# A change to a kernel

A Trainium2 kernel in raw Bass. Each change is traced through the code before it is run; then its result is given, and at the end why.

## The inputs

From the reference program:

~~~python
kernel_name = 'mk_adaln_d2_jaxref_r8_c1f089'
~~~

The reference program's inputs, by name, type and shape:

~~~text
L0_attn_x: float32 [4, 1024, 128]
L0_attn_Wq: float32 [128, 128]
L0_attn_Wk: float32 [128, 128]
L0_attn_Wv: float32 [128, 128]
L0_attn_Wo: float32 [128, 128]
L0_attn_bo: float32 [128]
L0_attn_rel_emb: float32 [32, 16]
L0_ffn_Wg: float32 [8, 128]
L0_ffn_W1: float32 [8, 256, 128]
L0_ffn_b1: float32 [8, 256]
L0_ffn_A1: float32 [8, 16, 128]
L0_ffn_B1: float32 [8, 256, 16]
L0_ffn_W2: float32 [8, 128, 256]
L0_ffn_b2: float32 [8, 128]
L0_ffn_A2: float32 [8, 16, 256]
L0_ffn_B2: float32 [8, 128, 16]
L0_ffn_W3: float32 [8, 256, 128]
L0_ffn_b3: float32 [8, 256]
L0_ffn_A3: float32 [8, 16, 128]
L0_ffn_B3: float32 [8, 256, 16]
L0_c: float32 [4, 128]
L0_wmod: float32 [128, 768]
L1_attn_Wq: float32 [128, 1024]
L1_attn_Wk: float32 [128, 1024]
L1_attn_Wv: float32 [128, 1024]
L1_attn_Wr: float32 [1024, 128]
L1_ffn_wqkv: float32 [2, 128, 1536]
L1_ffn_q_scale: float32 [2, 64]
L1_ffn_k_scale: float32 [2, 64]
L1_ffn_wo: float32 [2, 512, 128]
L1_ffn_ln_g: float32 [2, 128]
L1_ffn_ln_b: float32 [2, 128]
L1_ffn_w1: float32 [2, 128, 682]
L1_ffn_b1: float32 [2, 682]
L1_ffn_w2: float32 [2, 341, 128]
L1_ffn_b2: float32 [2, 128]
L1_c: float32 [4, 128]
L1_wmod: float32 [128, 768]
~~~

## The kernel

This version passes the check below. Parts that the changes do not touch are left out, as marked.

~~~python
import math
from contextlib import ExitStack
import numpy as np
import concourse.bass as bass
from concourse import mybir
F32 = mybir.dt.float32
F32R = mybir.dt.float32r
BF16 = mybir.dt.bfloat16
U32 = mybir.dt.uint32
ALU = mybir.AluOpType
ACT = mybir.ActivationFunctionType
AX = mybir.AxisListType.X
ds = bass.ds
P = 128
BATCH, SEQ, DIM = 4, 1024, 128
TOKENS = BATCH * SEQ
TILES = TOKENS // P
TB = SEQ // P
BANK = 512
HEADS = 16
PAIRS = BATCH * HEADS // 2
HI_BITS = 0xFFFFF000
BIG = 1e30
BUCKETS, MAX_DISTANCE = 32, 128
EXPERTS, HIDDEN, RANK = 8, 256, 16
LDEPTH, LHEADS, LDH, LWIN = 2, 8, 64, 64
INNER = LHEADS * LDH
LHID = int(DIM * 4 * 2 / 3)
EPS = 1e-5
def bias_selector():
    n = 255 - np.arange(384)
    exact = BUCKETS // 2
    pos = np.maximum(n, 1).astype(np.float32)
    large = exact + (np.log(pos / exact) / np.float32(math.log(MAX_DISTANCE / exact)) * (BUCKETS - exact)).astype(np.int32)
    bucket = np.where(n < exact, np.maximum(n, 0), np.minimum(large, BUCKETS - 1))
    sel = np.zeros((BUCKETS + 1, 384), np.float32)
    sel[bucket, np.arange(384)] = -1.0
    sel[BUCKETS - 1] += 1.0
    sel[:, n < 0] = 0.0
    sel[BUCKETS, n < 0] = BIG
    return sel
def rotary_tables():
    half = np.arange(0, LDH, 2, dtype=np.float32)
    inv = (1.0 / 10000.0 ** (half / LDH)).astype(np.float32)
# ... lines 45 to 47 left out
    base = ((half + 0.4 * LDH) / (1.4 * LDH)).astype(np.float32)
    power = ((t - SEQ // 2) / float(LWIN // 2)).astype(np.float32)
    s = (base[None, :] ** power[:, None]).astype(np.float32)
    s = np.concatenate([s, s], -1)
    sign = np.where(np.arange(LDH) < LDH // 2, -1.0, 1.0).astype(np.float32)
    c, n = np.cos(f), np.sin(f) * sign
    return np.stack([c * s, n * s, c / s, n / s]).astype(np.float32)
def band_mask():
    d = np.arange(P)[:, None] + P - np.arange(2 * P)[None, :]
    return np.where((d >= 0) & (d <= LWIN), 0.0, BIG).astype(np.float32)
class Chip:
    pass
def allocate(nc, ctx, g):
    def sb(name, shape, dt=F32):
        return ctx.enter_context(nc.sbuf_tensor(name, shape, dt))
    g.x = sb("x", [P, TILES, DIM])
    g.hT = sb("hT", [P, TOKENS])
    g.ident = sb("ident", [P, P])
    g.mod_cols = sb("mod_cols", [P, 2, 6, BATCH])
    g.gate_rows = sb("gate_rows", [P, 2, 2, BATCH, DIM])
    g.ps = ctx.enter_context(nc.psum_tensor("ps", [P, 8, BANK], F32))
# ... lines 69 to 74 left out
def setup(nc, g):
    stage_sems = []
    with ExitStack() as ctx:
        ctx.callback(give_back, nc, stage_sems)
        def sb(name, shape, dt=F32):
            return ctx.enter_context(nc.sbuf_tensor(name, shape, dt))
        def sem(name):
            return kept(nc, stage_sems, name)
        cT = sb("cT", [P, 2, BATCH])
        silu_c = sb("silu_c", [P, 2, BATCH])
# ... lines 85 to 97 left out
        loaded, bias_loaded, rel_one, silu_done, wide, mod_mm, mod_out, bias_out, stored, step = map(sem, (
            "set_loaded", "set_bias_loaded", "set_rel_one", "set_silu", "set_wide", "set_mod_mm",
            "set_mod_out", "set_bias_out", "set_stored", "set_step"))
        with nc.Block() as block:
            @block.sync
            def _(sp):
                sp.dma_start(cT[:], g.cT).then_inc(loaded, 16)
# ... lines 105 to 129 left out
            def _(pe):
# ... lines 131 to 134 left out
                for l in range(2):
                    for j in range(6):
                        col = (l * 6 + j) * BATCH
# ... lines 138 to 182 left out
def norm_modulate(nc, g, layer, which, add_ga_bo=False, shift=False):
    tag = f"n{layer}{which}_"
    stage_sems = []
    with ExitStack() as ctx:
        ctx.callback(give_back, nc, stage_sems)
        def sem(name):
            return kept(nc, stage_sems, tag + name)
# ... lines 190 to 196 left out
        held = sem("held")
        s_cols, c_cols = g.mod_cols[:, layer, 3 * which, :], g.mod_cols[:, layer, 3 * which + 1, :]
        with nc.Block() as block:
# ... lines 200 to 225 left out
            def _(act):
                with act.Fori(0, BATCH) as b:
# ... lines 228 to 230 left out
                    for half in range(2):
                        for rows in (TOP, LOW) if shift else (slice(0, P),):
                            dst = shifted(g.zA, rows, b, half * BANK, BANK) if shift else \
                                g.hT[:, ds(b * SEQ + half * BANK, BANK)]
                            last = act.activation(dst, g.ps[rows, half, :], ACT.Identity, bias=s_cols[rows, ds(b, 1)],
                                                  scale=c_cols[rows, ds(b, 1)])
# ... lines 237 to 247 left out
def split_project(nc, g):
    stage_sems = []
    with ExitStack() as ctx:
        ctx.callback(give_back, nc, stage_sems)
        def sb(name, shape, dt=F32):
            return ctx.enter_context(nc.sbuf_tensor(name, shape, dt))
        def sem(name):
            return kept(nc, stage_sems, name)
# ... lines 256 to 319 left out
        self.rows = 32 if layer == 0 else 64
# ... lines 321 to 346 left out
    def product(self, J, s):
        if s and s - 1 < self.steps(J - 1):
            return J - 1, s - 1
        if s == 0 and self.steps(J - 2) == 8:
            return J - 2, 7
        return None, None
# ... lines 353 to 372 left out
def settle(eng, sem):
    eng.sem_inc(sem, 1)
def turns(eng, plan, turn):
    last = plan.JOBS // 4 - 1
# ... lines 377 to 385 left out
def attention(nc, g, layer):
    plan = Plan(layer)
    tag = f"a{layer}_"
    rows = plan.rows
# ... lines 390 to 393 left out
    with ExitStack() as ctx:
        ctx.callback(give_back, nc, stage_sems)
        def sb(name, shape, dt=F32):
            return ctx.enter_context(nc.sbuf_tensor(tag + name, shape, dt))
        def sem(name):
            return kept(nc, stage_sems, tag + name)
# ... lines 400 to 413 left out
        probs = [sb(f"probs{n}", [P, 2, 4, SEQ]) for n in range(2)]
        turned = [[sb(f"turned{h}{n}", [P, BANK]) for n in range(2)] for h in range(2)]
        plain_min = sb("plain_min", [P, 16])
        row_min = sb("row_min", [P, 16])
        row_sum = sb("row_sum", [P, 2, 8])
        inv_sum = sb("inv_sum", [P, 8])
        inv_wide = sb("inv_wide", [P, 4, 2, 64])
        inv_rows = sb("inv_rows", [P, BANK])
        out_T = sb("out_T", [P, BANK])
# ... lines 423 to 426 left out
        scores_done = sem("scores_done")
        plain_done = sem("plain_done")
        min_done = sem("min_done")
        probs_done = sem("probs_done")
        turn_done = [sem(f"turn_done{h}") for h in range(2)]
        turned_out = [sem(f"turned_out{h}") for h in range(2)]
        product_done = sem("product_done")
        inv_done = sem("inv_done")
        wide_done = sem("wide_done")
        out_done = sem("out_done")
# ... lines 437 to 441 left out
            v_done = sem("v_done")
# ... lines 443 to 448 left out
            v_done = sem("v_done")
        cleared = sem("cleared")
        held = {e: sem("held_" + e) for e in ("dve", "pool", "sp")}
        def unit(u):
            return u // 2, u % 2
        with nc.Block() as block:
# ... lines 455 to 724 left out
            def _(act):
# ... lines 726 to 735 left out
                def turn(it, jj, J):
                    for s in range(8):
                        i, h = unit(s)
                        if 0 <= J - 1 < JOBS and s < plan.steps(J - 1):
                            wait(act, turn_done[1], it, jj, lambda J2: plan.step(J2 - 1) + s + 1)
                            wait(act, product_done, it, jj, lambda J2: plan.step(J2 - 1) + s - 1)
                            off = plan.first(J - 1, s)
                            act.activation(turned[1][s % 2][:, off:], turn_bank[1][:, off:], ACT.Copy)\
                               .then_inc(turned_out[1], 1)
                        if J < JOBS:
                            wait(act, min_done, it, jj, lambda J2: 8 * J2 + s + 1)
                            if s == 0:
                                wait(act, turn_done[1], it, jj, lambda J2: plan.step(J2 - 1))
                                wait(act, inv_done, it, jj, lambda J2: J2 - 1)
                            slot = 8 * (J % 2) + s
                            width = plan.width(J, i)
                            act.activation(probs[J % 2][:, h, i, 0:width], scores_bank(s)[:, 0:width], ACT.Exp,
                                           bias=row_min[:, slot:slot + 1], scale=-1.0,
                                           accum_out=row_sum[:, J % 2, s:s + 1]).then_inc(probs_done, 1)
                        for key in plan.items(J, s):
                            if key[0] == "prep" and key[2] >= 8:
                                wait(act, item_done, it, jj, lambda J2: plan.index["prep", J2 // 2 + 1, key[2]] + 1)
                                copy_v(it, jj, J, key)
                            if key[0] == "r":
                                wait(act, item_done, it, jj, lambda J2: plan.index["r", J2 - 1, 0] + 1)
                                wait(act, out_done, it, jj, lambda J2: J2 - 1)
                                act.activation(inv_rows[:], shared, ACT.Copy).then_inc(item_out, 1)
# ... lines 763 to 766 left out
def experts(nc, g):
# ... lines 768 to 770 left out
    with ExitStack() as ctx:
        ctx.callback(give_back, nc, stage_sems)
        def sb(name, shape, dt=F32):
            return ctx.enter_context(nc.sbuf_tensor("e_" + name, shape, dt))
        def sem(name):
            return kept(nc, stage_sems, "e_" + name)
# ... lines 777 to 784 left out
        b2 = sb("b2", [EXPERTS, DIM])
# ... lines 786 to 803 left out
        loaded, low_done, merged = sem("loaded"), sem("low_done"), sem("merged")
        logit_mm, logit_out, turn_done, route, exp_done, gate_turned, gate_out = map(sem, (
            "logit_mm", "logit_out", "turn_done", "route", "exp_done", "gate_turned", "gate_out"))
        merges = [("13", a, e) for a in range(2) for e in range(0, EXPERTS, 2)] + [("2", 0, e) for e in range(0, EXPERTS, 2)]
        with nc.Block() as block:
# ... lines 809 to 815 left out
            def _(pe):
# ... lines 817 to 827 left out
                for n, (kind, a, e) in enumerate(merges):
                    if n >= 4:
                        pe.wait_ge(merged, n - 3)
                    for j in range(2):
# ... lines 832 to 834 left out
                        else:
                            for m in range(2):
                                col = (2 * j + m) * DIM
# ... lines 838 to 860 left out
            def _(dve):
# ... lines 862 to 879 left out
                wide = [P, TILES, EXPERTS]
# ... lines 881 to 898 left out
        with nc.Block() as block:
# ... lines 900 to 936 left out
            def _(act):
                act.sem_inc(bias_out, 1)
                with act.Fori(0, CHUNKS) as c:
                    for i in range(EM):
                        act.wait_ge(up_done, c * EM + i + 1)
                        act.activation(silu[i % 2][:], g.ps[:, i % 2, :], ACT.Silu, bias=b13[:, 0, i // 2, i % 2:i % 2 + 1])\
                           .then_inc(silu_done, 1)
                        if i == 1:
                            act.wait_ge(bias_mm, c + 2)
                            act.wait_ge(gated_done, c + 1)
                            act.activation(acc[:].rearrange("p t d -> p (t d)"), g.ps[:, 6, :], ACT.Copy).then_inc(bias_out, 1)
            @block.vector
            def _(dve):
                dve.sem_inc(hidden_done, 2)
                dve.sem_inc(acc_done, 2)
                dve.sem_inc(gated_done, 1)
                def accumulate(c, e):
# ... lines 954 to 958 left out
                    for t in range(4):
                        last = dve.scalar_tensor_tensor(
                            acc[:, t, :], g.ps[:, 4 + e % 2, t * DIM:(t + 1) * DIM],
                            gates[:, ds(c * 4 + t, 1), e:e + 1].rearrange("p a e -> p (a e)"), acc[:, t, :], ALU.mult, ALU.add)
                    last.then_inc(acc_done, 1)
                with dve.Fori(0, CHUNKS) as c:
                    for e in range(EXPERTS):
                        for m in range(2):
# ... lines 967 to 969 left out
                            dve.scalar_tensor_tensor(hidden[e % 2][m][:], g.ps[:, 2 + i % 2, :], b13[:, 1, e, m:m + 1],
                                                     silu[i % 2][:], ALU.add, ALU.mult).then_inc(hidden_done, 1)
# ... lines 972 to 975 left out
                    dve.tensor_tensor(gated[:], acc[:], g.gate_rows[:, 0, 1, ds(c // 2, 1), :].to_broadcast([P, 4, DIM]),
                                      ALU.mult).then_inc(gated_done, 1)
                    dve.wait_ge(gated_done, c + 2)
                    rowsx = g.x[:, ds(c * 4, 4), :]
                    dve.tensor_tensor(rowsx, rowsx, gated[:], ALU.add).then_inc(x_done, 1)
def shifted(z, rows, b, t0, n):
    lo = t0 + (1 if rows.start else 0)
    return z[rows, ds(b, 1), ds(lo, n)].rearrange("p a t -> p (a t)")
TOP, LOW = slice(0, 64), slice(64, 128)
def local_attention(nc, g, layer):
    stage_sems = []
    with ExitStack() as ctx:
        ctx.callback(give_back, nc, stage_sems)
        def sb(name, shape, dt=F32):
            return ctx.enter_context(nc.sbuf_tensor(f"t{layer}_{name}", shape, dt))
# ... lines 991 to 1001 stand in the diff
        norm = sb("norm", [P, 16])
        inv_norm = sb("inv_norm", [P, 16])
# ... lines 1004 to 1033 stand in the diff
                for dst, src in ((w[:], g.wqkv[layer]), (wo[:], g.wo[layer]), (rot[:], g.rotary), (mask[:], g.band)):
                    sp.dma_start(dst, src).then_inc(loaded, 16)
                for n, src in enumerate((g.q_scale, g.k_scale)):
# ... lines 1037 to 1208 stand in the diff
                        d, o = slice(32 * h, 32 * h + 32), slice(32 - 32 * h, 64 - 32 * h)
                        last = dve.tensor_tensor(rot[:, :, a, 1, d], rot[:, :, a, 1, d], sc[:, o].unsqueeze(1).to_broadcast([P, TB, 32]), ALU.mult)
                    last = dve.tensor_tensor(rot[:, :, a, 0, :], rot[:, :, a, 0, :], sc.unsqueeze(1).to_broadcast([P, TB, LDH]), ALU.mult)
                last.then_inc(tables, 1)
# ... lines 1213 to 1288 stand in the diff
        ctx.callback(give_back, nc, stage_sems)
        def sb(name, shape, dt=F32):
            return ctx.enter_context(nc.sbuf_tensor(f"m{layer}_{name}", shape, dt))
        def sem(name):
            return kept(nc, stage_sems, f"m{layer}_{name}")
        CHUNKS = TOKENS // BANK
        SIZES = (P, P, LHID - 2 * P)
        w1 = sb("w1", [P, 2 * LHID])
        w1_scaled = sb("w1_scaled", [P, 2 * LHID])
        w2 = sb("w2", [P, 3, DIM])
        b1 = sb("b1", [P, 2, 3])
        cols = sb("cols", [P, 3])
        mean_of = sb("mean_of", [P, P])
        centred = sb("centred", [P, BANK])
        squares = sb("squares", [P, BANK])
# ... lines 1304 to 1309 left out
        loaded, ready, shift_mm, folded = sem("loaded"), sem("ready"), sem("shift_mm"), sem("folded")
        mean_done, centred_done, square_done, var_done, eps_done, std_done, rstd_done, normed_done = map(sem, (
            "mean_done", "centred_done", "square_done", "var_done", "eps_done", "std_done", "rstd_done", "normed_done"))
        up_done, gelu_done, hidden_done, down_done, z_done, held = map(sem, (
            "up_done", "gelu_done", "hidden_done", "down_done", "z_done", "held"))
        def unit_cols(k, j):
            start = k * LHID + j * P
            return slice(start, start + SIZES[j])
        def z_shifted(z, c):
            return z[:, ds(c // 2, 1), ds((c % 2) * BANK, BANK)].rearrange("p a t -> p (a t)")
        with nc.Block() as block:
            @block.sync
            def _(sp):
                for dst, src in ((w1[:], g.mw1[layer]), (w2[:], g.mw2[layer]), (b1[:], g.mb1[layer]), (cols[:], g.mcols[layer])):
                    sp.dma_start(dst, src).then_inc(loaded, 16)
            @block.gpsimd
            def _(pool):
                pool.memset(mean_of[:], 1.0 / DIM).then_inc(ready, 1)
            @block.tensor
            def _(pe):
                def mean(n, c):
                    pe.wait_ge(centred_done, n + 1)
                    pe.matmul(g.ps[:, 0, :], mean_of[:], z_shifted(g.zB, c), start=True, stop=True).then_inc(mean_done, 1)
                def var(n):
                    pe.wait_ge(square_done, n + 1)
                    pe.wait_ge(eps_done, n + 1)
                    pe.matmul(g.ps[:, 1, :], mean_of[:], squares[:], start=True, stop=True).then_inc(var_done, 1)
# ... lines 1337 to 1344 left out
                def down(c, u, j):
                    pe.wait_ge(hidden_done, c * 3 + j + 3)
                    if j == 0:
                        pe.wait_ge(z_done, c + 1)
                    pe.matmul(g.ps[:, 6 + u, :], w2[0:SIZES[j], j, :], hidden[j][0:SIZES[j], :], start=(j == 0),
                              stop=(j == 2)).then_inc(down_done, 1)
                pe.sem_inc(down_done, 3)
                pe.wait_ge(loaded, 64)
                pe.wait_ge(ready, 1)
# ... lines 1354 to 1373 left out
            def _(act):
                def square(n):
                    act.wait_ge(centred_done, n + 2)
                    if not isinstance(n, int):
                        act.wait_ge(var_done, n)
                    act.activation(squares[:], centred[:], ACT.Square).then_inc(square_done, 1)
# ... lines 1380 to 1382 left out
                def gate(c, u, j):
                    i = 3 * u + j
                    act.wait_ge(up_done, c * 3 + j + 1)
                    rows = slice(0, SIZES[j])
# ... lines 1387 to 1399 left out
            def _(dve):
# ... lines 1401 to 1416 left out
                def norm(n, u):
# ... lines 1418 to 1423 left out
                def multiply(c, u, j):
                    i = 3 * u + j
                    rows = slice(0, SIZES[j])
# ... lines 1427 to 1430 left out
                def add(c, u):
                    dve.wait_ge(down_done, c * 3 + 6)
                    for rows in (TOP, LOW):
                        t0 = (c % 2) * BANK
                        last = dve.scalar_tensor_tensor(shifted(g.zA, rows, c // 2, t0, BANK), g.ps[rows, 6 + u, :], cols[rows, 2:3],
                                                        shifted(g.zB, rows, c // 2, t0, BANK), ALU.add, ALU.add)
                    last.then_inc(z_done, 1)
# ... lines 1438 to 1458 left out
        def sem(name):
            return kept(nc, stage_sems, "f_" + name)
# ... lines 1461 to 1492 left out
def program(nc, g, stages=("l0a", "l0f", "l1a", "l1f")):
    with ExitStack() as ctx:
# ... lines 1495 to 1514 left out
        if "l1f" in stages:
            g.zA = ctx.enter_context(nc.sbuf_tensor("zA", [P, BATCH, SEQ + 1], F32))
            g.zB = ctx.enter_context(nc.sbuf_tensor("zB", [P, BATCH, SEQ + 1], F32))
# ... lines 1518 to 1525 left out
def store(nc, g):
    stored = nc.alloc_semaphore("stored")
# ... lines 1528 to 1597 left out
~~~

## The check

Each version is built for the chip and then run in the instruction-level simulator with its race detector on. The run must end, and the outputs must be finite and agree with the reference within bounds. A version can fail by a data race, a semaphore race, a deadlock, NaN or inf, wrong values, a read of memory that it has not written, or a refusal by the build. The simulator fills memory that was never written with NaN and refuses most reads of bytes that still belong to an earlier tile.

## Change 1, to the kernel above

~~~diff
--- before.py
+++ after.py
@@ -991,11 +991,12 @@
         def sem(name):
             return kept(nc, stage_sems, f"t{layer}_{name}")
         G = 4
+        KEYS = P + LWIN
         w = sb("w", [P, 3 * INNER])
         wo = sb("wo", [P, 4, DIM])
         scale_rows = sb("scale_rows", [P, 2, LDH])
         rot = sb("rot", [P, TB, 2, 2, LDH])
-        mask = sb("mask", [P, 2, 192])
+        mask = sb("mask", [P, 2, KEYS])
         half = sb("half", [P, 16])
         h_tile = [sb(f"h_tile{n}", [P, P]) for n in range(2)]
         squares = sb("squares", [P, 2 * INNER])
@@ -1004,30 +1005,52 @@
         by_cos = sb("by_cos", [P, 16, LDH])
         by_sin = sb("by_sin", [P, 16, LDH])
         rotated = sb("rotated", [P, 16, LDH])
-        q_T = [sb(f"q_T{n}", [P, 4, P]) for n in range(2)]
-        k_T = [sb(f"k_T{n}", [P, 4, P]) for n in range(4)]
-        v = [sb(f"v{n}", [P, INNER]) for n in range(4)]
+        q_T = [[sb(f"q_T{n}{odd}", [P, 4, P]) for odd in range(2)] for n in range(2)]
+        k_ring = sb("k_ring", [P, 4, (TB + 1) * P])
+        v_ring = sb("v_ring", [P, TB + 1, INNER])
         row_min = sb("row_min", [P, 2, G])
-        row_sum = sb("row_sum", [P, 2, 2 * G])
-        inv_sum = sb("inv_sum", [P, 2 * G])
+        row_sum = sb("row_sum", [P, 2, G])
+        inv_sum = sb("inv_sum", [P, 2, G])
         probs = [sb(f"probs{n}", [P, G, 2 * P]) for n in range(2)]
         probs_T = [sb(f"probs_T{n}", [P, 2, BANK]) for n in range(2)]
-        out = sb("out", [P, INNER])
         out_T = sb("out_T", [P, 4, P])
-        loaded, ready, tables = sem("loaded"), sem("ready"), sem("tables")
-        h_done, qkv_done, square_done, v_done, sum_done, rotate_done = map(sem, (
-            "h_done", "qkv_done", "square_done", "v_done", "sum_done", "rotate_done"))
-        root_done, inv_done, pool_step, rotated_done = map(sem, ("root_done", "inv_done", "pool_step", "rotated_done"))
-        scores_done, min_done, probs_done = map(sem, ("scores_done", "min_done", "probs_done"))
-        turn_done, out5, out6 = map(sem, ("turn_done", "out5", "out6"))
-        product_done, norm_out, proj_done, sum_inv, inv_sum_done, held = map(sem, (
-            "product_done", "norm_out", "proj_done", "sum_inv", "inv_sum_done", "held"))
-        qk_banks = g.ps[:, 0:2, :].rearrange("p a n -> p (a n)")
+        h_done = sem("h_done")
+        qkv_done = sem("qkv_done")
+        square_done, v_done = sem("square_done"), sem("v_done")
+        sum_done = sem("sum_done")
+        root_done = sem("root_done")
+        floor_done, inv_done = sem("floor_done"), sem("inv_done")
+        rotate_done = sem("rotate_done")
+        pool_step = sem("pool_step")
+        rotated_done = sem("rotated_done")
+        front_done = sem("front_done")
+        q_out, k_out = sem("q_out"), sem("k_out")
+        proj_done = sem("proj_done")
+        z_done = sem("z_done")
+        scores_done = sem("scores_done")
+        min_done = sem("min_done")
+        probs_done = sem("probs_done")
+        inv_sum_done = sem("inv_sum_done")
+        scaled_done = sem("scaled_done")
+        turn_done = sem("turn_done")
+        turned5, turned6 = sem("turned5"), sem("turned6")
+        product_done = sem("product_done")
+        out_done = sem("out_done")
+        loaded, ready, tables, held = sem("loaded"), sem("ready"), sem("tables"), sem("held")
+        held_dve = sem("held_dve")
         heads_of = lambda ap: ap.rearrange("p (h d) -> p h d", d=LDH)
-        G0, BACK, G1, FRONT = range(4)
-        USES = 4 * TB
-        def use(t, k):
-            return 4 * t - 1 + k if t else (0, None, 1, 2)[k]
+        flat = lambda ap: ap.rearrange("p j t -> p (j t)")
+        def reach(eng, sem, count):
+            if not isinstance(count, int) or count > 0:
+                eng.wait_ge(sem, count)
+        def batches(eng, turn):
+            for t in range(TB):
+                turn(0, t)
+            with eng.Fori(1, BATCH) as b:
+                for t in range(TB):
+                    turn(b, t)
+        def exists(b, t, n):
+            return not isinstance(b, int) or t - n >= 0
         with nc.Block() as block:
             @block.sync
             def _(sp):
@@ -1037,172 +1060,267 @@
                     sp.dma_start(scale_rows[:, n, :], src[layer].partition_broadcast(P)).then_inc(loaded, 16)
             @block.gpsimd
             def _(pool):
-                pool.memset(half[:], 0.5)
-                for t in probs + [k_T[3], v[3]]:
-                    last = pool.memset(t[:], 0.0)
-                last.then_inc(ready, 1)
                 def take(b, t):
                     pool.tensor_copy(h_tile[t % 2][:], g.zA[:, ds(b, 1), ds(t * P, P)].rearrange("p a t -> p (a t)"))\
                         .then_inc(h_done, 1)
-                def front(n, nxt, turns_before):
-                    pool.wait_ge(sum_done, n + 1)
+                def front(n):
+                    reach(pool, sum_done, n + 1)
                     settle(pool, held)
                     pool.tensor_tensor(norm[:], norm[:], half[:], ALU.pow).then_inc(root_done, 1)
-                    if nxt is not None:
-                        pool.wait_ge(qkv_done, n + 1)
-                        take(*nxt)
-                    pool.wait_ge(rotate_done, n + 2)
+                    reach(pool, rotate_done, n + 1)
                     settle(pool, held)
-                    if turns_before is not None:
-                        pool.wait_ge(turn_done, turns_before)
-                        settle(pool, held)
+                    reach(pool, front_done, n)
+                    settle(pool, held)
                     pool.tensor_tensor(rotated[:], by_cos[:], by_sin[:], ALU.add).then_inc(pool_step, 1)
-                    pool.wait_ge(pool_step, n + 1)
-                    pool.wait_ge(inv_done, n + 1)
+                    reach(pool, pool_step, n + 1)
+                    settle(pool, held)
+                    reach(pool, inv_done, n + 1)
                     settle(pool, held)
                     pool.tensor_tensor(rotated[:], rotated[:], inv_norm[:].unsqueeze(2).to_broadcast([P, 16, LDH]),
                                        ALU.mult).then_inc(rotated_done, 1)
+                def scale(k, s):
+                    reach(pool, inv_sum_done, k + 1)
+                    settle(pool, held)
+                    pool.tensor_tensor(probs[s][:, :, P - LWIN:], probs[s][:, :, P - LWIN:],
+                                       inv_sum[:, s, :].unsqueeze(2).to_broadcast([P, G, KEYS]), ALU.mult)\
+                        .then_inc(scaled_done, 1)
                 take(0, 0)
                 take(0, 1)
-                front(0, (0, 2), None)
-                with pool.Fori(0, BATCH) as b:
-                    for t in range(TB):
-                        b2 = b if t + 3 < TB else (b + 1) % BATCH
-                        front(b * TB + t + 1, (b2, (t + 3) % TB), b * USES + use(t, G0) + 1)
+                pool.memset(half[:], 0.5)
+                for t in probs + [k_ring] + q_T[0] + q_T[1]:
+                    pool.memset(t[:], 0.0)
+                pool.memset(v_ring[:, 0, :], 0.0).then_inc(ready, 1)
+                pool.wait_ge(ready, 1)
+                front(0)
+                pool.wait_ge(qkv_done, 1)
+                take(0, 2)
+                def turn(b, t):
+                    T = b * TB + t
+                    front(T + 1)
+                    scale(2 * T, 0)
+                    reach(pool, qkv_done, T + 2)
+                    ahead = t + 3
+                    take(b if ahead < TB else (b + 1) % BATCH, ahead % TB)
+                    scale(2 * T + 1, 1)
+                batches(pool, turn)
             @block.tensor
             def _(pe):
-                pe.wait_ge(loaded, 96)
-                pe.wait_ge(ready, 1)
-                pe.sem_inc(product_done, 2)
                 def qkv(n, t):
-                    pe.wait_ge(h_done, n + 1)
-                    pe.wait_ge(rotate_done, n + 1)
-                    pe.wait_ge(v_done, n + 1)
-                    pe.wait_ge(square_done, n + 1)
+                    reach(pe, h_done, n + 1)
+                    reach(pe, rotate_done, n)
+                    reach(pe, square_done, 2 * n)
                     for a in range(3):
+                        if a == 2:
+                            reach(pe, v_done, n)
+                            reach(pe, z_done, n - 3)
                         mm = pe.matmul(g.ps[:, a, :], h_tile[t % 2][:], w[:, a * INNER:(a + 1) * INNER], start=True, stop=True)
                     mm.then_inc(qkv_done, 1)
-                def scores(b, t, s):
-                    pe.wait_ge(probs_done, b * 2 * TB + 2 * t + s + 1)
-                    pe.wait_ge(out5, b * USES + use(t, G0) + 1)
-                    pe.wait_ge(out6, b * USES + use(t, G0) + 1)
+                def scores(k, t, s):
+                    reach(pe, probs_done, k)
                     for j in range(G):
                         h = s * G + j
-                        r = slice(64 * (h % 2), 64 * (h % 2) + 64)
-                        for prev in range(2):
-                            keys = k_T[(t - 1 + prev) % 4]
-                            col = j // 2 * 2 * P + prev * P
-                            mm = pe.matmul(g.ps[:, 3 + j % 2, col:col + P], q_T[t % 2][r, h // 2, :],
-                                           keys[r, h // 2, :], start=True, stop=True)
+                        mm = pe.matmul(g.ps[:, 3 + j // 2, j % 2 * KEYS:(j % 2 + 1) * KEYS], q_T[t % 2][h % 2][:, h // 2, :],
+                                       k_ring[:, h // 2, t * P + P - LWIN:(t + 2) * P], start=True, stop=True)
                     mm.then_inc(scores_done, 1)
-                def banks_free(b, t, k):
-                    n = b * USES + use(t, k) + 1
-                    pe.wait_ge(out5, n)
-                    pe.wait_ge(out6, n)
-                def turn(b, t, s):
-                    banks_free(b, t, G0 if s == 0 else G1)
-                    pe.wait_ge(probs_done, b * 2 * TB + 2 * t + s + 2)
+                def turn_probs(k, s):
+                    reach(pe, scaled_done, k + 1)
+                    if s == 0:
+                        reach(pe, turned5, k)
+                        reach(pe, turned6, k)
                     for j in range(G):
-                        for prev in range(2):
-                            col = j * 2 * P + prev * P
-                            mm = pe.transpose(g.ps[:, 5 + col // BANK, col % BANK:col % BANK + P],
-                                              probs[s][:, j, prev * P:(prev + 1) * P], g.ident[:])
+                        for own in range(2):
+                            col = j % 2 * 2 * P + own * P
+                            mm = pe.transpose(g.ps[:, 5 + j // 2, col:col + P], probs[s][:, j, own * P:(own + 1) * P], g.ident[:])
                     mm.then_inc(turn_done, 1)
-                def product(b, t, s):
-                    n = b * USES + use(t, (G0, G1)[s]) + 2
-                    pe.wait_ge(out5, n)
-                    pe.wait_ge(out6, n)
-                    pe.wait_ge(v_done, b * TB + t + 2)
-                    if s == 0:
-                        pe.wait_ge(norm_out, b * TB + t + 1)
-                    for j in range(G):
-                        h = s * G + j
-                        for prev in range(2):
-                            col = j * 2 * P + prev * P
-                            mm = pe.matmul(g.ps[:, 7, h * LDH:(h + 1) * LDH],
-                                           probs_T[s][:, col // BANK, col % BANK:col % BANK + P],
-                                           v[(t - 1 + prev) % 4][:, h * LDH:(h + 1) * LDH], start=(prev == 0), stop=(prev == 1))
+                def product(k, t, s):
+                    reach(pe, turned5, k + 1)
+                    reach(pe, turned6, k + 1)
+                    reach(pe, out_done, k)
+                    for pair in range(2):
+                        for own in range(2):
+                            for odd in range(2):
+                                h = s * G + 2 * pair + odd
+                                col = odd * 2 * P + own * P
+                                mm = pe.matmul(g.ps[64 * odd:64 * odd + 64, 7, h // 2 * P:(h // 2 + 1) * P],
+                                               v_ring[:, t + own, h * LDH:(h + 1) * LDH], probs_T[s][:, pair, col:col + P],
+                                               start=(own == 0), stop=(own == 1), tile_position=(0, 64 * odd))
                     mm.then_inc(product_done, 1)
-                def back(b, t, at_use):
-                    pe.wait_ge(out5, b * USES + at_use + 1)
-                    pe.wait_ge(out6, b * USES + at_use + 1)
-                    pe.wait_ge(norm_out, b * TB + t + 2)
+                def project(n):
+                    reach(pe, out_done, 2 * n + 2)
+                    reach(pe, v_done, n + 4 if not isinstance(n, int) else min(n + 4, BATCH * TB + 2))
                     for j in range(4):
-                        mm = pe.transpose(g.ps[:, 5, j * P:(j + 1) * P], out[:, j * P:(j + 1) * P], g.ident[:])
-                    mm.then_inc(turn_done, 1)
-                    pe.wait_ge(out5, b * USES + at_use + 2)
-                    for j in range(4):
-                        mm = pe.matmul(g.ps[:, 6, 0:P], wo[:, j, :], out_T[:, j, :], start=(j == 0), stop=(j == 3))
+                        mm = pe.matmul(g.ps[:, 2, 0:P], wo[:, j, :], out_T[:, j, :], start=(j == 0), stop=(j == 3))
                     mm.then_inc(proj_done, 1)
-                def front_turn(n, free):
-                    pe.wait_ge(rotated_done, n + 1)
-                    if free is not None:
-                        banks_free(*free)
+                def front_turn(n):
+                    reach(pe, rotated_done, n + 1)
+                    reach(pe, turned5, 2 * n - 1)
+                    reach(pe, turned6, 2 * n - 1)
                     for a in range(2):
                         for j in range(4):
                             mm = pe.transpose(g.ps[:, 5 + a, j * P:(j + 1) * P],
                                               rotated[:, 8 * a + 2 * j:8 * a + 2 * j + 2, :].rearrange("p h d -> p (h d)"),
                                               g.ident[:])
-                    mm.then_inc(turn_done, 1)
+                    mm.then_inc(front_done, 1)
+                def turn(b, t):
+                    T = b * TB + t
+                    scores_at(b, t, 0)
+                    if exists(b, t, 2):
+                        project(T - 2)
+                    if exists(b, t, 1):
+                        turn_probs(2 * T - 1, 1)
+                        product(2 * T - 2, (t - 1) % TB, 0)
+                    qkv(T + 2, t + 2)
+                    scores_at(b, t, 1)
+                    turn_probs(2 * T, 0)
+                    front_turn(T + 1)
+                    if exists(b, t, 1):
+                        product(2 * T - 1, (t - 1) % TB, 1)
+                def scores_at(b, t, s):
+                    T = b * TB + t
+                    if s == 0:
+                        reach(pe, q_out, T + 1)
+                        reach(pe, k_out, T + 1)
+                    scores(2 * T + s, t, s)
+                pe.wait_ge(loaded, 96)
+                pe.wait_ge(ready, 1)
                 qkv(0, 0)
-                front_turn(0, None)
-                with pe.Fori(0, BATCH) as b:
-                    for t in range(TB):
-                        n = b * TB + t + 1
-                        scores(b, t, 0)
-                        qkv(n, t + 1)
-                        turn(b, t, 0)
-                        scores(b, t, 1)
-                        product(b, t, 0)
-                        if t:
-                            back(b, t - 1, use(t, BACK))
-                        turn(b, t, 1)
-                        front_turn(n, (b, t, FRONT))
-                        product(b, t, 1)
-                    back(b, TB - 1, USES - 1)
+                front_turn(0)
+                qkv(1, 1)
+                batches(pe, turn)
+                last = BATCH * TB - 1
+                project(last - 1)
+                pe.wait_ge(q_out, last + 2)
+                pe.wait_ge(k_out, last + 2)
+                turn_probs(2 * last + 1, 1)
+                product(2 * last, TB - 1, 0)
+                product(2 * last + 1, TB - 1, 1)
+                pe.wait_ge(z_done, last)
+                project(last)
             @block.scalar
             def _(act):
-                act.sem_inc(square_done, 1)
-                act.sem_inc(v_done, 1)
-                act.sem_inc(probs_done, 1)
-                def front(n, t):
-                    act.wait_ge(qkv_done, n + 1)
-                    if not isinstance(n, int):
-                        act.wait_ge(sum_done, n)
-                    act.activation(squares[:], qk_banks, ACT.Square).then_inc(square_done, 1)
-                    if not isinstance(n, int):
-                        act.wait_ge(product_done, n * 2 - 2)
-                    act.activation(v[t % 4][:], g.ps[:, 2, :], ACT.Copy).then_inc(v_done, 1)
-                def exps(b, t, s):
-                    i = b * 2 * TB + 2 * t + s
-                    act.wait_ge(min_done, i + 1)
-                    act.wait_ge(turn_done, b * USES + use(t, G0) + 1)
+                def square(n):
+                    reach(act, qkv_done, n + 1)
+                    reach(act, sum_done, n)
+                    for a in range(2):
+                        act.activation(squares[:, a * INNER:(a + 1) * INNER], g.ps[:, a, :], ACT.Square).then_inc(square_done, 1)
+                def take_v(n, t):
+                    reach(act, qkv_done, n + 1)
+                    act.activation(v_ring[:, t % TB + 1, :], g.ps[:, 2, :], ACT.Copy).then_inc(v_done, 1)
+                def exps(k, s):
+                    reach(act, min_done, k + 1)
+                    reach(act, turn_done, k - 1)
+                    reach(act, inv_sum_done, k - 1)
                     for j in range(G):
-                        mm = act.activation(probs[s][:, j, 64:], g.ps[:, 3 + j % 2, j // 2 * 256 + 64:j // 2 * 256 + 256], ACT.Exp,
-                                            bias=row_min[:, s, j:j + 1], scale=-1.0,
-                                            accum_out=row_sum[:, t % 2, s * G + j:s * G + j + 1])
-                    mm.then_inc(probs_done, 1)
-                def evacuate(b, at_use, dst):
-                    act.wait_ge(turn_done, b * USES + at_use + 2)
-                    act.activation(dst, g.ps[:, 6, :], ACT.Copy).then_inc(out6, 1)
-                def group_out(b, t, s):
-                    act.wait_ge(product_done, b * 2 * TB + 2 * t + s + 1)
-                    evacuate(b, use(t, (G0, G1)[s]), probs_T[s][:, 1, :])
-                flat = lambda t4: t4[:].rearrange("p j t -> p (j t)")
-                front(0, 0)
-                act.wait_ge(turn_done, 1)
-                act.activation(flat(k_T[0]), g.ps[:, 6, :], ACT.Copy).then_inc(out6, 1)
-                with act.Fori(0, BATCH) as b:
-                    for t in range(TB):
-                        exps(b, t, 0)
-                        front(b * TB + t + 1, t + 1)
-                        group_out(b, t, 0)
-                        exps(b, t, 1)
-                        group_out(b, t, 1)
-                        evacuate(b, use(t, FRONT), flat(k_T[(t + 1) % 4]))
+                        done = act.activation(probs[s][:, j, P - LWIN:], g.ps[:, 3 + j // 2, j % 2 * KEYS:(j % 2 + 1) * KEYS],
+                                              ACT.Exp, bias=row_min[:, s, j:j + 1], scale=-1.0,
+                                              accum_out=row_sum[:, s, j:j + 1])
+                    done.then_inc(probs_done, 1)
+                def evacuate(k, s):
+                    reach(act, turn_done, k + 1)
+                    reach(act, product_done, k - 1)
+                    act.activation(probs_T[s][:, 1, :], g.ps[:, 6, :], ACT.Copy).then_inc(turned6, 1)
+                def take_out(k, s):
+                    reach(act, product_done, k + 1)
+                    act.activation(flat(out_T[:, 2 * s:2 * s + 2, :]), g.ps[:, 7, 2 * s * P:2 * (s + 1) * P], ACT.Copy)\
+                       .then_inc(out_done, 1)
+                def take_k(n, t):
+                    reach(act, front_done, n + 1)
+                    t = t % TB + 1
+                    act.activation(k_ring[:, :, t * P:(t + 1) * P], g.ps[:, 6, :].rearrange("p (j t) -> p j t", j=4), ACT.Copy)\
+                       .then_inc(k_out, 1)
+                def turn(b, t):
+                    T = b * TB + t
+                    exps(2 * T, 0)
+                    if exists(b, t, 1):
+                        evacuate(2 * T - 1, 1)
+                        take_out(2 * T - 2, 0)
+                    square(T + 2)
+                    exps(2 * T + 1, 1)
+                    take_v(T + 2, t + 2)
+                    evacuate(2 * T, 0)
+                    take_k(T + 1, t + 1)
+                    if exists(b, t, 1):
+                        take_out(2 * T - 1, 1)
+                act.wait_ge(ready, 1)
+                square(0)
+                take_v(0, 0)
+                take_k(0, 0)
+                square(1)
+                take_v(1, 1)
+                batches(act, turn)
+                last = BATCH * TB - 1
+                evacuate(2 * last + 1, 1)
+                take_out(2 * last, 0)
+                take_out(2 * last + 1, 1)
             @block.vector
             def _(dve):
+                def rotate(n, t, a):
+                    reach(dve, square_done, 2 * n + 1 + a)
+                    if a == 0:
+                        reach(dve, pool_step, n)
+                    wide = [P, 8, LDH]
+                    qk = heads_of(g.ps[:, a, :])
+                    dve.tensor_tensor(by_cos[:, 8 * a:8 * a + 8, :], qk, rot[:, t % TB, a, 0, :].unsqueeze(1).to_broadcast(wide), ALU.mult)
+                    for h in range(2):
+                        d, o = slice(32 * h, 32 * h + 32), slice(32 - 32 * h, 64 - 32 * h)
+                        last = dve.tensor_tensor(by_sin[:, 8 * a:8 * a + 8, d], qk[:, :, o],
+                                                 rot[:, t % TB, a, 1, d].unsqueeze(1).to_broadcast([P, 8, 32]), ALU.mult)
+                    if a == 1:
+                        last.then_inc(rotate_done, 1)
+                def sum_squares(n):
+                    reach(dve, square_done, 2 * n + 2)
+                    dve.tensor_reduce(norm[:], heads_of(squares[:]), AX, ALU.add).then_inc(sum_done, 1)
+                def invert_norm(n):
+                    reach(dve, root_done, n + 1)
+                    reach(dve, rotated_done, n)
+                    dve.tensor_scalar(inv_norm[:], norm[:], 1e-12, None, ALU.max).then_inc(floor_done, 1)
+                    reach(dve, floor_done, n + 1)
+                    dve.reciprocal(inv_norm[:], inv_norm[:]).then_inc(inv_done, 1)
+                def mins(k, t, s):
+                    reach(dve, scores_done, k + 1)
+                    settle(dve, held_dve)
+                    for j in range(G):
+                        sc = g.ps[:, 3 + j // 2, j % 2 * KEYS:(j % 2 + 1) * KEYS]
+                        last = dve.tensor_tensor_reduce(out=sc, in0=sc, in1=mask[:, min(t, 1), :], scale=1.0, scalar=3e38,
+                                                        op0=ALU.add, op1=ALU.min, accum_out=row_min[:, s, j:j + 1])
+                    last.then_inc(min_done, 1)
+                def invert_sum(k, s):
+                    reach(dve, probs_done, k + 1)
+                    reach(dve, scaled_done, k - 1)
+                    dve.reciprocal(inv_sum[:, s, :], row_sum[:, s, :]).then_inc(inv_sum_done, 1)
+                def evacuate(k, s):
+                    reach(dve, turn_done, k + 1)
+                    reach(dve, product_done, k - 1)
+                    dve.tensor_copy(probs_T[s][:, 0, :], g.ps[:, 5, :]).then_inc(turned5, 1)
+                def take_q(n, t):
+                    reach(dve, front_done, n + 1)
+                    for odd, rows in enumerate((TOP, LOW)):
+                        last = dve.tensor_copy(flat(q_T[t % 2][odd][rows]), g.ps[rows, 5, :])
+                    last.then_inc(q_out, 1)
+                def add(n, b, t):
+                    reach(dve, proj_done, n + 1)
+                    for rows in (TOP, LOW):
+                        last = dve.tensor_tensor(shifted(g.zB, rows, b, t * P, P), shifted(g.zA, rows, b, t * P, P),
+                                                 g.ps[rows, 2, 0:P], ALU.add)
+                    last.then_inc(z_done, 1)
+                def turn(b, t):
+                    T = b * TB + t
+                    mins(2 * T, t, 0)
+                    invert_norm(T + 1)
+                    if exists(b, t, 2):
+                        add(T - 2, b if t >= 2 else b - 1, (t - 2) % TB)
+                    if exists(b, t, 1):
+                        evacuate(2 * T - 1, 1)
+                    invert_sum(2 * T, 0)
+                    rotate(T + 2, t + 2, 0)
+                    mins(2 * T + 1, t, 1)
+                    rotate(T + 2, t + 2, 1)
+                    evacuate(2 * T, 0)
+                    take_q(T + 1, t + 1)
+                    invert_sum(2 * T + 1, 1)
+                    sum_squares(T + 2)
                 dve.wait_ge(loaded, 96)
+                dve.wait_ge(ready, 1)
                 for a in range(2):
                     sc = scale_rows[:, a, :]
                     for h in range(2):
@@ -1213,76 +1331,19 @@
                 dve.wait_ge(tables, 1)
                 dve.tensor_scalar(rot[:, :, 0], rot[:, :, 0], -8.0, None, ALU.mult).then_inc(tables, 1)
                 dve.wait_ge(tables, 2)
-                dve.sem_inc(rotate_done, 1)
-                dve.sem_inc(norm_out, 1)
-                def front_sum(n, t):
-                    dve.wait_ge(square_done, n + 2)
-                    dve.tensor_reduce(norm[:], heads_of(squares[:]), AX, ALU.add).then_inc(sum_done, 1)
-                    if not isinstance(n, int):
-                        dve.wait_ge(pool_step, n)
-                    wide = [P, 8, LDH]
-                    for a in range(2):
-                        qk = heads_of(g.ps[:, a, :])
-                        dve.tensor_tensor(by_cos[:, 8 * a:8 * a + 8, :], qk, rot[:, t % TB, a, 0, :].unsqueeze(1).to_broadcast(wide), ALU.mult)
-                        for h in range(2):
-                            d, o = slice(32 * h, 32 * h + 32), slice(32 - 32 * h, 64 - 32 * h)
-                            last = dve.tensor_tensor(by_sin[:, 8 * a:8 * a + 8, d], qk[:, :, o],
-                                                     rot[:, t % TB, a, 1, d].unsqueeze(1).to_broadcast([P, 8, 32]), ALU.mult)
-                    last.then_inc(rotate_done, 1)
-                def front_inv(n):
-                    dve.wait_ge(root_done, n + 1)
-                    if not isinstance(n, int):
-                        dve.wait_ge(rotated_done, n)
-                    dve.tensor_scalar(inv_norm[:], norm[:], 1e-12, None, ALU.max).then_inc(sum_inv, 1)
-                    dve.wait_ge(sum_inv, n + 1)
-                    dve.reciprocal(inv_norm[:], inv_norm[:]).then_inc(inv_done, 1)
-                def mins(b, t, s):
-                    dve.wait_ge(scores_done, b * 2 * TB + 2 * t + s + 1)
-                    settle(dve, held)
-                    for j in range(G):
-                        sc = g.ps[:, 3 + j % 2, j // 2 * 256 + 64:j // 2 * 256 + 256]
-                        last = dve.tensor_tensor_reduce(out=sc, in0=sc, in1=mask[:, min(t, 1), :], scale=1.0, scalar=3e38,
-                                                        op0=ALU.add, op1=ALU.min, accum_out=row_min[:, s, j:j + 1])
-                    last.then_inc(min_done, 1)
-                def evacuate(b, at_use, dst):
-                    dve.wait_ge(turn_done, b * USES + at_use + 2)
-                    dve.tensor_copy(dst, g.ps[:, 5, :]).then_inc(out5, 1)
-                def group_out(b, t, s):
-                    dve.wait_ge(product_done, b * 2 * TB + 2 * t + s + 1)
-                    evacuate(b, use(t, (G0, G1)[s]), probs_T[s][:, 0, :])
-                def normalise(b, t):
-                    dve.wait_ge(probs_done, b * 2 * TB + 2 * t + 3)
-                    dve.reciprocal(inv_sum[:], row_sum[:, t % 2, :]).then_inc(inv_sum_done, 1)
-                    dve.wait_ge(product_done, b * 2 * TB + 2 * t + 4)
-                    dve.wait_ge(inv_sum_done, b * TB + t + 1)
-                    dve.tensor_tensor(heads_of(out[:]), heads_of(g.ps[:, 7, :]), inv_sum[:].unsqueeze(2).to_broadcast([P, 8, LDH]),
-                                      ALU.mult).then_inc(norm_out, 1)
-                def back(b, t, at_use):
-                    evacuate(b, at_use, out_T[:].rearrange("p j t -> p (j t)"))
-                    dve.wait_ge(proj_done, b * TB + t + 1)
-                    for rows in (TOP, LOW):
-                        last = dve.tensor_tensor(shifted(g.zB, rows, b, t * P, P), shifted(g.zA, rows, b, t * P, P),
-                                                 g.ps[rows, 6, 0:P], ALU.add)
-                    last.then_inc(out6, 1)
-                flat = lambda t4: t4[:].rearrange("p j t -> p (j t)")
-                front_sum(0, 0)
-                front_inv(0)
-                dve.wait_ge(turn_done, 1)
-                dve.tensor_copy(flat(q_T[0]), g.ps[:, 5, :]).then_inc(out5, 1)
-                with dve.Fori(0, BATCH) as b:
-                    for t in range(TB):
-                        n = b * TB + t + 1
-                        mins(b, t, 0)
-                        front_sum(n, t + 1)
-                        group_out(b, t, 0)
-                        mins(b, t, 1)
-                        if t:
-                            back(b, t - 1, use(t, BACK))
-                        front_inv(n)
-                        group_out(b, t, 1)
-                        evacuate(b, use(t, FRONT), flat(q_T[(t + 1) % 2]))
-                        normalise(b, t)
-                    back(b, TB - 1, USES - 1)
+                rotate(0, 0, 0)
+                rotate(0, 0, 1)
+                sum_squares(0)
+                invert_norm(0)
+                take_q(0, 0)
+                rotate(1, 1, 0)
+                rotate(1, 1, 1)
+                sum_squares(1)
+                batches(dve, turn)
+                last = BATCH * TB - 1
+                add(last - 1, BATCH - 1, TB - 2)
+                evacuate(2 * last + 1, 1)
+                add(last, BATCH - 1, TB - 1)
 def mlp(nc, g, layer):
     stage_sems = []
     with ExitStack() as ctx:
~~~

### Trace

1. Diff, in order.
 - Allocations: `mask` by `KEYS`=192. `q_T` is two slots of two zero-padded tiles. `k_ring` [P,4,1152] and `v_ring` [P,9,512] replace `k_T` and `v`. `row_sum` and `inv_sum` go per group. `out` goes.
 - Semaphores: 31 single-purpose ones. `use`, `USES` and the opening credits go. `reach` skips waits of zero or less; `batches` unrolls batch 0 and loops over 1 to 3.
 - Pool: `front`, new `scale` of `probs`, memsets, `take`.
 - PE: `qkv` banks 0-2, scores 3-4, transposes 5-6, product 7 (transposed, column tiles), `project` bank 2.
 - ACT: squares, `v_ring`, exps, bank 6, bank 7 to `out_T`, `k_ring`.
 - DVE: rotate, mins, reciprocals, bank 5, `q_T`, add. Then the epilogues.

2. Space. `k_ring` 18432 + `v_ring` 18432 + `q_T` 8192 replace 4096+8192+8192+2048, so growth is 22528 bytes. The stage sums to about 99.5 KB; x, hT, zA, zB, gate_rows and ident add about 74.5 KB. About 174 KB stands against roughly 208 KiB, well clear.

3. Shapes. `q_T[t % 2][h % 2][:, h // 2, :]` is zero in the other head's 64 rows, so K=128 gives one head's dot product. Keys run from `t * P + P - LWIN` to `(t+2)*P`, which is 192. Tile t sits at slot t+1: t=0 reads slot 0 (zeros) and 1, t=7 reads 7 and 8. Outputs end at column 384 of a bank. The mask still uses `min(t, 1)`, and its width is unchanged.

4. Can columns 0-63 of `probs` bring NaN? All of `probs` is memset before `ready`; exps and `scale` touch only `P - LWIN:`. `v_ring[:, 0, :]` is zeroed also. ACT, DVE and PE all wait for `ready`. No NaN there.

5. Product layout. `turn_probs` puts head j at bank 5+j//2, column j%2*256+own*128. `product` reads `probs_T[s][:, pair, col:col+P]` with col = odd*256+own*128, the same place. Output rows 64*odd, columns h//2*128 make `out_T[:, h//2, :]` with row 64*(h%2)+d, which is what `wo[:, j, :]` took from the old transpose of `out`.
 Do starts break open groups in bank 7? The order is own=0 odd=0, own=0 odd=1, own=1 odd=0, own=1 odd=1. The Trainium skill's PSUM page says the bits are cleared per bank and 32-partition quadrant; odd=0 writes quadrants 0-1 and odd=1 quadrants 2-3. The next pair starts only after both stop. The sums survive. `tile_position=(0, 64 * odd)` matches the output's start partition and K=128 starts at row 0.

6. Banks 5-6. At turn T, `turn_probs(2T-1,1)` has no turned wait. Does it overwrite `front_turn(T)`? `scores_at(...,0)` waited `q_out` and `k_out` ≥ T+1, which is takes 0..T. `turn_probs(2T)` waits turned ≥ 2T, evacuations through 2T-1. `front_turn(T+1)` waits 2T+1, through 2T. T=0: 0 skipped, then 1. T=31: 62 and 63. In the epilogue 33 on `q_out`/`k_out` precedes `turn_probs(63)`. Every reader is finished.

7. Bank 2. `qkv(T+2)` at a=2 waits `v_done` ≥ T+2 and `z_done` ≥ T-1, covering add(T-2). `project(T-2)` waits `v_done` ≥ T+2, so take_v(T+1) has read it; add(T-3) was covered by the previous turn's qkv. Tail: `project(30)` needs min(34,34), and take_v runs 2+32=34 times; `project(31)` gets min(35,34)=34 and `z_done` ≥ 31. Counts are met.

8. Banks 0-1. `rotate(n,t,a)` waits `square_done` ≥ 2n+1+a, so DVE enters bank a after ACT's square of it. The next qkv waits `rotate_done` n and `square_done` 2n. `squares` is guarded by `sum_done`. `norm`: pow(T+1), then `invert_norm(T+1)` on `root_done`, then sum_squares(T+2) later on DVE. `by_cos` waits `pool_step` n, `rotated` waits `front_done` n, `inv_norm` waits `rotated_done` n, and the in-place reciprocal waits `floor_done`.

9. Banks 3-4 and probs. `scores(k)` waits `probs_done` ≥ k, so exps(k-1) has left, which frees `row_min` also. exps(k) waits `turn_done` ≥ k-1 (the reader of probs at k-2) and `inv_sum_done` ≥ k-1 (the reader of row_sum). `scale(k)` waits inv_sum(k), which waited probs(k). `invert_sum(k)` waits `scaled_done` ≥ k-1. `turn_probs` waits `scaled_done` ≥ k+1. Each reuse distance is two.

10. Rings. take_v(T+2) at t=6 writes slot 1 and at t=7 slot 2. Their readers were tiles 0-2 of the batch. take_v waits qkv(T+2), issued after product(2T-2); the TensorE page states that matmuls complete in program order. take_k(T+1) waits `front_done`, likewise after the scores. First reads of v: product(2T-2) at turn T follows the previous qkv(T+1), which waited `v_done` ≥ T+1, covering tile T-1. At T=1 that is 2 for tile 0.
 `q_T[(T+1)%2]` was last read by scores of T-1, earlier on PE. `h_tile`: take(T+3) waits `qkv_done` ≥ T+2.

11. take_out(2T-2) writes a half of what project(T-2) reads. It waits for product(2T-2), issued after that projection. product(k) waits `out_done` ≥ k. evacuate(k) waits `product_done` ≥ k-1 for `probs_T[s]`.

12. Deadlock, turn T. PE first needs only results of turn T-1: `probs_done` 2T, `out_done` 2T-2, `scaled_done` 2T. Then qkv needs add(T-2), after project(T-2). scores(2T+1) needs exps(2T), first on ACT. turn_probs(2T) needs Pool `scale(2T)`, after `front(T+1)`, which needs `inv_done` T+2 from DVE straight after mins(2T). invert_sum(2T) precedes rotate on DVE. rotate(T+2,0) needs `pool_step` T+2 from front(T+1) and square(T+2). product(2T-1) needs take_out(2T-2), early on ACT. No cycle.
 Prologue: front(0), front_turn(0), take_q/take_k(0) proceed in that chain; take(0,2) follows front(0) on Pool, and qkv(1) follows front_turn(0) on PE. Epilogue: DVE add(30), evacuate(63), add(31) follow PE's order.

13. Loop indices. In `Fori(1, BATCH)`, t=0 and 1 add to b-1 with tile (t-2)%8 = 6, 7. In batch 0 `exists` excludes them. `2 * n` with a register expression resembles `n * 2 - 2` in the old ACT `front`. Each awaited semaphore but `loaded`, whose waits take the full 96, is incremented by one engine in order; `held` and `held_dve` are split and not waited on.

14. Weighing: no fault was found. The riskiest new access is `turn_probs(2T-1,1)` onto banks 5-6 with no turned wait; `reach(pe, q_out, T + 1)` with its `k_out` twin closes it. The residual risk is builder treatment of `tile_position` with fp32 operands. The forecast is that the version should pass.

Verdict before the run: it passes the check (chance of passing: 85 in 100).

### Result

The version passed the check.

## Why change 1 passed

A near version failed with a data race:

~~~text
PsumBankConflict: PSUM bank conflict (core 0): Activation READ(ps) and the earlier DVE READ(ps) both use PSUM bank 0, partitions 0-31, and nothing orders them: the earlier instruction is DVE instruction #5769 and engine Activation is only synchronized with DVE instructions through #5759.
Prior Instruction I-12963 : DVE TensorTensor out=[dt.float32@t0_by_sin_set+32:[[1024, 128], [64, 8], [1, 32]]] in=[dt.float32@ps_set:[[4096, 128], [64, 8], [1, 32]], dt.float32@t0_rot_set+96:[[2048, 128], [0, 8], [1, 32]]] op=AluOpType.mult 
[cut]
~~~

From that version to this one (the hunks that bear on the fault; 7 others are left out):

~~~diff
--- before.py
+++ after.py
@@ -1040,5 +1039,4 @@
         loaded, ready, tables, held = sem("loaded"), sem("ready"), sem("tables"), sem("held")
         held_dve = sem("held_dve")
-        qk_banks = g.ps[:, 0:2, :].rearrange("p a n -> p (a n)")
         heads_of = lambda ap: ap.rearrange("p (h d) -> p h d", d=LDH)
         flat = lambda ap: ap.rearrange("p j t -> p (j t)")
@@ -1111,5 +1109,5 @@
                     reach(pe, h_done, n + 1)
                     reach(pe, rotate_done, n)
-                    reach(pe, square_done, n)
+                    reach(pe, square_done, 2 * n)
                     for a in range(3):
                         if a == 2:
@@ -1204,5 +1202,6 @@
                     reach(act, qkv_done, n + 1)
                     reach(act, sum_done, n)
-                    act.activation(squares[:], qk_banks, ACT.Square).then_inc(square_done, 1)
+                    for a in range(2):
+                        act.activation(squares[:, a * INNER:(a + 1) * INNER], g.ps[:, a, :], ACT.Square).then_inc(square_done, 1)
                 def take_v(n, t):
                     reach(act, qkv_done, n + 1)
@@ -1257,6 +1256,6 @@
             def _(dve):
                 def rotate(n, t, a):
+                    reach(dve, square_done, 2 * n + 1 + a)
                     if a == 0:
-                        reach(dve, qkv_done, n + 1)
                         reach(dve, pool_step, n)
                     wide = [P, 8, LDH]
@@ -1270,5 +1269,5 @@
                         last.then_inc(rotate_done, 1)
                 def sum_squares(n):
-                    reach(dve, square_done, n + 1)
+                    reach(dve, square_done, 2 * n + 2)
                     dve.tensor_reduce(norm[:], heads_of(squares[:]), AX, ALU.add).then_inc(sum_done, 1)
                 def invert_norm(n):
~~~

The easiest break is in banks 0 and 1, where ACT squares and DVE rotates the same `qkv` output. `square(n)` makes one read per bank, each ending in `.then_inc(square_done, 1)`. `rotate` begins with `reach(dve, square_done, 2 * n + 1 + a)`, so for n=0 DVE enters bank 0 at 1 and bank 1 at 2. The reverse order holds too: `qkv` waits for `rotate_done` n, and the next squares wait for that `qkv`.

The near version squared both banks in one instruction through `qk_banks`, and `rotate` waited, at a=0, for `qkv_done` and `pool_step`, never for `square_done`. Both engines were released by the same matmuls. Its message names a DVE TensorTensor that writes `by_sin` from offset 32 and reads `rot` at offset 96. That is the h=1 multiply of `rotate` with a=0 and t % 8 = 0. The Activation instruction is cut from the message, but in the printed ACT block only `square` reads bank 0.

The deciding rule is in the message, "both use PSUM bank 0, partitions 0-31, and nothing orders them". The Trainium skill's PSUM page agrees: two engines on one bank and quadrant collide, two reads included. The counts were rescaled to match: `2 * n` in `qkv`, `2 * n + 2` in `sum_squares`.

The trace in hindsight. The forecast was right. Step 8 decided it, with the per-bank `square_done` counts before each rotate. Step 14 ranked banks 5-6 as the riskiest place, whereas the near run broke in banks 0-1, which step 8 had closed.

Step 9 is false in "Each reuse distance is two": banks 3-4 are reused by every group, a distance of one, as its own `probs_done` ≥ k shows. Distance two holds for `probs`, `row_min`, `row_sum` and `inv_sum`.

The other counts recompute, among them 31 semaphores, 22528 bytes, 34 `take_v` calls and waits of 33. The pass settles step 14's doubt about the build's treatment of `tile_position` with fp32 operands. It settles nothing about the chip.

To carry over. When two engines both read one matmul's PSUM output, check that a semaphore orders the two reads bank by bank. When one read is split into two increments, recount every wait on that semaphore.
